# A change to a kernel

A Trainium2 kernel in raw Bass. Each change is traced through the code before it is run; then its result is given, and at the end why.

## The inputs

From the reference program:

~~~python
kernel_name = 'mk_lm_tower_d1_tok_ids256_r4_a6d926'
~~~

The reference program's inputs, by name, type and shape:

~~~text
x: int32 [8, 512]
mask_BSS_b0_1: bool [8, 512, 512]
fside_BSS_rel_dist: float32 [8, 512, 512]
L0_tok_atom_embed: float32 [100, 64]
L0_tok_neighbor_embed: float32 [100, 64]
L0_tok_w_rd: float32 [64]
L0_tok_w1: float32 [128, 64]
L0_tok_b1: float32 [64]
L0_tok_gamma: float32 [64]
L0_tok_beta: float32 [64]
L0_tok_w2: float32 [64, 64]
L0_tok_b2: float32 [64]
L0_attn_Wq_comp: float32 [64, 64]
L0_attn_Wkv_comp: float32 [64, 64]
L0_attn_Wqc: float32 [64, 48]
L0_attn_Wqr: float32 [64, 16]
L0_attn_Wkc: float32 [64, 48]
L0_attn_Wkr: float32 [64, 16]
L0_attn_Wv: float32 [64, 64]
L0_ffn_Wq_pk: float32 [64, 512]
L0_ffn_pk_keys: float32 [2, 64, 8, 32]
L0_ffn_Wq: float32 [64, 512]
L0_ffn_keys_table: float32 [32768, 64]
L0_ffn_values_table: float32 [32768, 64]
L0_ffn_Wo: float32 [512, 64]
~~~

## The kernel

This version passes the check below. Parts that the changes do not touch are left out, as marked.

~~~python
import concourse.bass as bass
from concourse import mybir
from contextlib import ExitStack
F32 = mybir.dt.float32
BF16 = mybir.dt.bfloat16
U32 = mybir.dt.uint32
U8 = mybir.dt.uint8
ALU = mybir.AluOpType
ACT = mybir.ActivationFunctionType
AX = mybir.AxisListType
P = 128
NB, T, D = 8, 512, 64
NT = T // P
H = 8
DH = 2
GH = H - DH
NK = 64
TOPK = 16
LANES = 2 * H
SLOTS = 4
EPS = 1e-5
LOW = -3.0e38
STAIR = [(0, 1, 16), (1, 1, 8), (2, 2, 5), (4, 4, 3), (8, 8, 1)]
NCHUNK = NK * NK // P
GROUP = 4
RING = 2
HOTS_AT = 5
# ... lines 28 to 35 stand in the diff
    def __init__(self, plan, full, free, banks):
        self.uses, self.at = {}, {}
        self.full_sem, self.free_sem, self.banks = full, free, banks
        for step, bank in plan:
            self.at[step] = (bank, self.uses.get(bank, 0))
            self.uses[bank] = self.uses.get(bank, 0) + 1
    def bank(self, step):
        return self.banks[self.at[step][0]]
    def full(self, step):
        return self.full_sem[self.at[step][0]]
    def free(self, step):
        return self.free_sem[self.at[step][0]]
    def wait_full(self, eng, b, step):
        bank, n = self.at[step]
        eng.wait_ge(self.full_sem[bank], b * self.uses[bank] + n + 1)
    def wait_free(self, eng, b, step):
        bank, n = self.at[step]
        eng.wait_ge(self.free_sem[bank], b * self.uses[bank] + n + 1)
# ... lines 54 to 88 left out
BACK = attention_plan() + [("out", "O")]
DENSE = [use for d in range(DH) for use in
         [(f"{x}{d},{m}", x) for m in range(NCHUNK) for x in ("L", "D")] + [(f"acc{d}", "A"), (f"kv{d}", "A")]]
RANKS = [("stair0", "L"), ("stair1", "D")] + [(f"log{t}", "A") for t in range(NT)]
def merge(a, b, na=1, nb=1):
    ends = object()
    parts = [[a, next(a), na], [b, next(b), nb]]
    while parts:
        for part in list(parts):
            for _ in range(part[2]):
                yield part[1]
                part[1] = next(part[0], ends)
                if part[1] is ends:
                    parts.remove(part)
                    break
def drain(steps):
    for _ in steps:
        pass
def tower(nc, d, out):
    ctx = ExitStack()
    with ctx:
        def sb(name, shape, dt=F32):
            return ctx.enter_context(nc.sbuf_tensor(name, shape, dt))
        def sem(name):
            return ctx.enter_context(nc.semaphore(name))
# ... lines 114 to 134 left out
        tok = sb("tok", [P, NT, D])
        lnT = sb("lnT", [D, T])
# ... lines 137 to 165 left out
        parts = [sb(f"part{i}", [P, DH, T], BF16) for i in range(3)]
# ... lines 167 to 172 left out
        wgt = sb("wgt", [P, NT, GH * TOPK])
        rows = sb("rows", [P, SLOTS, TOPK, 2 * D])
        kv = sb("kv", [P, NT, H, 2 * D])
        kv_cur = sb("kv_cur", [P, NT, H, 2 * D])
        lnT_mid, lnT_cur = sb("lnT_mid", [D, T]), sb("lnT_cur", [D, T])
        tok_mid, tok_cur = sb("tok_mid", [P, NT, D]), sb("tok_cur", [P, NT, D])
# ... lines 179 to 183 left out
        front = Phase(FRONT, {n: sem("front_full_" + n) for n in names[:5]},
                      {n: sem("front_free_" + n) for n in names[:5]}, banks)
        back = Phase(BACK, {n: sem("back_full_" + n) for n in names[:5]},
                     {n: sem("back_free_" + n) for n in names[:5]}, banks)
        dense = Phase(DENSE, {n: sem("dense_full_" + n) for n in names[5:]},
                      {n: sem("dense_free_" + n) for n in names[5:]}, banks)
        ranks = Phase(RANKS, {n: sem("ranks_full_" + n) for n in names[5:]},
                      {n: sem("ranks_free_" + n) for n in names[5:]}, banks)
        spread_ready = sem("spread_ready")
        hot_ready, hot_used = sem("hot_ready"), sem("hot_used")
        high_done, mid_done, parts_ready = sem("high_done"), sem("mid_done"), sem("parts_ready")
        blocks_in = [sem(f"blocks_in{i}") for i in range(RING)]
        block_used = sem("block_used")
        weights_in, rel_in, adj_in, ids_in = sem("weights_in"), sem("rel_in"), sem("adj_in"), sem("ids_in")
        emb_in = sem("emb_in")
        rel_masked = sem("rel_masked")
        var_ready, rstd_ready, log_done = sem("var_ready"), sem("rstd_ready"), sem("log_done")
        gate_in, gate_exp = sem("gate_in"), sem("gate_exp")
        silu_ready = sem("silu_ready")
        ln_ready = sem("ln_ready")
        qk_ready = sem("qk_ready")
        front_max, front_norm = sem("front_max"), sem("front_norm")
# ... lines 206 to 211 stand in the diff
        tok_ready = sem("tok_ready")
        kv_ready = sem("kv_ready")
        y_out = sem("y_out")
        pe_holds, pool_holds, dve_holds, sp_holds = sem("pe_holds"), sem("pool_holds"), sem("dve_holds"), sem("sp_holds")
        vec = sem("vec")
        NW = 16 * len(w)
        TILES = NT * GH
# ... lines 219 to 222 left out
                dst = w[n][:, :] if n not in HIGH else w[n][D:P, :]
                eng.dma_start(dst, d[n]).then_inc(weights_in, 16)
        def place(c, g):
            t, h = (g % NT, g // NT) if is_last(c) else divmod(g, GH)
# ... lines 227 to 239 stand in the diff
        def _(sp):
            def load(b):
                one = bass.ds(b, 1)
                if not is_first(b):
# ... lines 244 to 247 left out
                if not is_first(b):
# ... lines 249 to 251 left out
            def store(b):
                back.wait_free(sp, b, "out")
                one = bass.ds(b, 1)
                sp.dma_start(out[one, :, :].rearrange("b (t p) n -> p (b t) n", p=P), y[:, :, :]).then_inc(y_out, 16)
            LOADS = NCHUNK // GROUP
            def stream(c):
                for n in range(DH * LOADS):
                    if n >= RING or not is_first(c):
                        sp.wait_ge(block_used, c * DH * NCHUNK + (n - RING + 1) * GROUP)
                    at = (n // LOADS) * NK * NK + (n % LOADS) * GROUP * P
# ... lines 262 to 277 left out
        def _(pool):
# ... lines 279 to 286 left out
            def gather_rows(c):
                for g in range(TILES):
# ... lines 289 to 295 left out
                    at = (h - DH) * TOPK
# ... lines 297 to 304 left out
        def _(pe):
            mm = nc.tensor.matmul
            def transposes(ph, b, step, parts, width):
# ... lines 308 to 310 left out
                for t, a in enumerate(parts):
                    last = nc.tensor.transpose(ph.bank(step)[0:width, t * P:(t + 1) * P], a, w["ident"][:, :])
                last.then_inc(ph.full(step), 1)
            def attend(ph, b, heads, fetch, queries, keys, values, norm, project=None):
                N = heads * NT
                def scores(n):
# ... lines 317 to 320 left out
                    step = f"S{h},{i}"
# ... lines 322 to 325 left out
                def output(h):
                    ph.wait_free(pe, b, f"P{h},{NT - 1}")
                    ph.wait_room(pe, b, f"o{h}")
                    for k in range(NT):
                        last = mm(ph.bank(f"o{h}")[0:D, k * P:], values(h, k), probT[:, k, k * P:],
# ... lines 331 to 345 left out
                def second(n):
# ... lines 347 to 349 left out
                    elif i == 1 and h:
                        output(h - 1)
                    elif i == 2 and h and project is not None:
                        project(h - 1)
                    elif i == 3 and h + 2 < heads:
                        fetch(h + 2, "q")
                yield from attention_steps(heads, first, second, prelude)
            def run_front(b):
                yield
                pe.wait_ge(rel_masked, b + 1)
                for j in range(NT):
                    transposes(front, b, f"rel{j}", [rel[:, t, j * P:(j + 1) * P] for t in range(NT)], P)
                pe.wait_ge(emb_in, b * 64 + 64)
                transposes(front, b, "emb", [emb[:, t, :] for t in range(NT)], P)
                yield
                for j in range(NT):
                    front.wait_free(pe, b, f"rel{j}")
                for j in range(NT):
                    last = mm(front.bank("nbr")[:, :], emb[:, j, :], relT[:, j, :], start=(j == 0), stop=(j == NT - 1))
                last.then_inc(front.full("nbr"), 1)
                yield
                front.wait_free(pe, b, "emb")
                front.wait_free(pe, b, "nbr")
                front.wait_room(pe, b, "h")
                for t in range(NT):
                    last = mm(front.bank("h")[:, t * D:(t + 1) * D], xT[:, t * P:(t + 1) * P], w["w1"][:, :], start=True, stop=True)
                last.then_inc(front.full("h"), 1)
                for _ in range(4):
                    yield
                pe.wait_ge(silu_ready, b + 1)
                transposes(front, b, "silu", [hid[:, t, :] for t in range(NT)], D)
                yield
                front.wait_free(pe, b, "silu")
                front.wait_room(pe, b, "tok")
                for t in range(NT):
                    last = mm(front.bank("tok")[:, t * D:(t + 1) * D], actT[:, t * P:(t + 1) * P], w["w2"][:, :], start=True, stop=True)
                last.then_inc(front.full("tok"), 1)
                yield
                yield
                pe.wait_ge(ln_ready, b * 2 + 1)
                transposes(front, b, "ln1", [hid[:, t, :] for t in range(NT)], D)
                yield
                front.wait_free(pe, b, "ln1")
                front.wait_room(pe, b, "comp")
                mm(front.bank("comp")[:, :], w["wcomp"][:, :], lnT[:, :], start=True, stop=True).then_inc(front.full("comp"), 1)
                yield
                front.wait_free(pe, b, "comp")
                for step, lhs, lo in (("qA", "wq_a", 0), ("qB", "wq_b", 0), ("kA", "wk_a", D), ("kB", "wk_b", D)):
                    front.wait_room(pe, b, step)
                    hold(pe, pe_holds)
                    mm(front.bank(step)[0:D, :], w[lhs][lo:lo + D, :], compT[lo:lo + D, :], start=True, stop=True).then_inc(front.full(step), 1)
                front.wait_room(pe, b, "v")
                hold(pe, pe_holds)
                for t in range(NT):
                    last = mm(front.bank("v")[:, t * D:(t + 1) * D], compT[D:P, t * P:(t + 1) * P], w["wv"][D:P, :], start=True, stop=True)
                last.then_inc(front.full("v"), 1)
                yield
                yield
                pe.wait_ge(qk_ready, b + 1)
                front.wait_free(pe, b, "v")
                yield from attend(front, b, 1, None, lambda h: qT, lambda h: kT, lambda h, k: val[:, k, :], front_norm)
                front.wait_free(pe, b, "o0")
                front.wait_room(pe, b, "att")
                for t in range(NT):
                    last = mm(front.bank("att")[:, t * D:(t + 1) * D], oT[:, t * P:(t + 1) * P], w["ident"][0:D, 0:D], start=True, stop=True)
                last.then_inc(front.full("att"), 1)
                yield
                yield
                pe.wait_ge(ln_ready, b * 2 + 2)
                transposes(front, b, "ln2", [hid[:, t, :] for t in range(NT)], D)
                yield
                front.wait_free(pe, b, "ln2")
                for m in range(4):
                    front.wait_room(pe, b, f"qpk{m}")
                    mm(front.bank(f"qpk{m}")[:, :], w["wpk"][:, m * P:(m + 1) * P], lnT[:, :], start=True, stop=True).then_inc(front.full(f"qpk{m}"), 1)
                yield
                for m in range(4):
                    front.wait_free(pe, b, f"qpk{m}")
                for t in range(NT):
                    for s in range(2):
                        front.wait_room(pe, b, f"sim{t},{s}")
                        for g in range(2):
                            m = 2 * s + g
                            last = mm(front.bank(f"sim{t},{s}")[:, g * 256:(g + 1) * 256], qpkT[:, m, t * P:(t + 1) * P],
                                      w["keys"][:, m * 256:(m + 1) * 256], start=True, stop=True)
                        last.then_inc(front.full(f"sim{t},{s}"), 1)
                    yield
                front.wait_all_free(pe, b)
            def run_back(c):
                src = kv if is_last(c) else kv_cur
                pe.wait_ge(cur_ready, c + 1)
                pe.wait_ge(tok_ready, c + 1)
                mm(back.bank("out")[:, 0:NT * D], w["ident"][:, :], tok_cur[:, :, :].rearrange("p t n -> p (t n)"), start=True, stop=False)
                if not is_last(c):
                    pe.wait_ge(kv_ready, c + 1)
                def fetch(h, what):
                    back.wait_room(pe, c, f"{what}{h}")
                    if what == "q":
                        hold(pe, pe_holds)
                        mm(back.bank(f"q{h}")[0:D, :], w["wq"][:, h * D:(h + 1) * D], lnT_cur[:, :], start=True, stop=True).then_inc(back.full(f"q{h}"), 1)
                        return
                    if is_last(c) and h >= DH:
                        pe.wait_ge(slot_free, c * TILES + (h - DH + 1) * NT + SLOTS)
                    elif is_last(c):
                        dense.wait_free(pe, c, f"kv{h}")
                    transposes(back, c, f"k{h}", [src[:, t, h, :] for t in range(NT)], P)
                def project(h):
                    back.wait_free(pe, c, f"o{h}")
                    for t in range(NT):
                        last = mm(back.bank("out")[:, t * D:(t + 1) * D], oT[:, t * P:(t + 1) * P], w["wo"][:, h * D:(h + 1) * D],
                                  start=False, stop=(h == H - 1 and t == NT - 1))
                    if h == H - 1:
                        last.then_inc(back.full("out"), 1)
# ... lines 463 to 469 stand in the diff
                        if hd == 0:
                            ranks.wait_room(pe, b, f"log{t}")
                        pe.wait_ge(hot_ready, b * NT * DH + t * DH + hd + 1)
                        last = nc.tensor.transpose(ranks.bank(f"log{t}")[:, hd * P:(hd + 1) * P],
                                                   logs[:, hd, :, :].rearrange("p s k -> p (s k)"), w["ident"][:, :])
                        if hd == DH - 1:
                            last.then_inc(ranks.full(f"log{t}"), 1)
                        for a in range(TOPK):
                            last = mm(ranks.bank(f"stair{hd}")[:, t * P:(t + 1) * P], hots[hd][:, a, :], ident16[:, :],
                                      start=(a == 0), stop=(a == TOPK - 1))
                        last.then_inc(hot_used, 1)
                    if t == NT - 1 and k == HOTS_AT + DH + 1:
                        pe.wait_ge(hot_used, b * NT * DH + NT * DH)
                        for hd in range(DH):
                            pe.sem_inc(ranks.full(f"stair{hd}"), 1)
                    if t == NT - 1 and k == TOP_STEPS - 1:
                        ranks.wait_all_free(pe, b)
                    yield
            def run_dense(c):
                pe.wait_ge(parts_ready, c * NT + NT)
                LOADS = NCHUNK // GROUP
                for n in range(DH * NCHUNK + 3):
                    hd, m = divmod(n, NCHUNK)
                    v = n - 2
                    headed = v > 0 and v % NCHUNK == 0
                    if headed:
                        pe.wait_ge(block_used, c * DH * NCHUNK + v)
                        pe.sem_inc(dense.full(f"acc{v // NCHUNK - 1}"), 1)
                    if n < DH * NCHUNK:
                        dense.wait_room(pe, c, f"L{hd},{m}")
                        for i in range(3):
                            last = mm(dense.bank(f"L{hd},{m}")[:, :], spread[:, m, :], parts[i][:, hd, :], start=(i == 0), stop=(i == 2))
                        last.then_inc(dense.full(f"L{hd},{m}"), 1)
                    if headed:
                        done = v // NCHUNK - 1
                        dense.wait_free(pe, c, f"acc{done}")
                        transposes(dense, c, f"kv{done}", [kvT[:, t * P:(t + 1) * P] for t in range(NT)], P)
                    if 0 <= v < DH * NCHUNK:
# ... lines 508 to 511 left out
                        if vm == 0:
                            dense.wait_room(pe, c, f"acc{vh}")
                        dense.wait_free(pe, c, f"D{vh},{vm}")
                        mm(dense.bank(f"acc{vh}")[:, :], block_rows[:, load % RING, k, :], dprob[v % 3][:, :],
                           start=(vm == 0), stop=(vm == NCHUNK - 1)).then_inc(block_used, 1)
                    if n < DH * NCHUNK:
                        dense.wait_room(pe, c, f"D{hd},{m}")
                        mm(dense.bank(f"D{hd},{m}")[:, :], spread[:, m, :], stairT[:, hd, :], start=True, stop=True).then_inc(dense.full(f"D{hd},{m}"), 1)
# ... lines 520 to 534 stand in the diff
            def copy(ph, b, step, dst, src, scale=1.0):
                ph.wait_full(act, b, step)
                fn(dst, src, ACT.Copy, scale=scale).then_inc(ph.free(step), 1)
            def rstd(b, n):
                act.wait_ge(var_ready, b * 3 + n + 1)
                fn(stat[:, 2, :], stat[:, 1, :], ACT.Ln).then_inc(log_done, 1)
                act.wait_ge(log_done, b * 3 + n + 1)
                fn(stat[:, 3, :], stat[:, 2, :], ACT.Exp, scale=-0.5).then_inc(rstd_ready, 1)
            def attend(ph, b, heads, fetch, norm_max):
# ... lines 544 to 560 left out
                def second(n):
# ... lines 562 to 564 left out
                    elif i == 1 and h:
                        copy(ph, b, f"o{h - 1}", oT[:, :], ph.bank(f"o{h - 1}")[0:D, :])
                    elif i == 3 and h + 2 < heads:
                        fetch(h + 2, "q")
                    if 1 <= n <= N:
                        h, i = divmod(n - 1, NT)
                        step = f"P{h},{i}"
                        copy(ph, b, step, probT[:, 0:i + 1, i * P:(i + 1) * P],
                             ph.bank(step)[:, 0:(i + 1) * P].rearrange("p (k q) -> p k q", q=P))
                yield from attention_steps(heads, first, second, prelude)
            def run_front(b):
                yield
                for j in range(NT):
                    copy(front, b, f"rel{j}", relT[:, j, :], front.bank(f"rel{j}")[:, :])
                copy(front, b, "emb", xT[0:D, :], front.bank("emb")[0:D, :])
                yield
                copy(front, b, "nbr", xT[D:P, :], front.bank("nbr")[D:P, :], scale=w["wrd"][D:P, 0:1])
                yield
                yield
                rstd(b, 0)
                yield
                act.wait_ge(gate_in, b + 1)
                fn(gate[:, :, :], hid[:, :, :], ACT.Exp, scale=-1.0).then_inc(gate_exp, 1)
                yield
                yield
                copy(front, b, "silu", actT[:, :], front.bank("silu")[0:D, :])
                yield
                yield
                rstd(b, 1)
                yield
                copy(front, b, "ln1", lnT[:, :], front.bank("ln1")[0:D, :])
                yield
                copy(front, b, "comp", compT[:, :], front.bank("comp")[:, :])
                yield
                copy(front, b, "v", val[:, :, :], front.bank("v")[:, 0:NT * D].rearrange("p (t n) -> p t n", n=D))
                yield
                yield
                yield from attend(front, b, 1, None, front_max)
                yield
                rstd(b, 2)
                yield
                copy(front, b, "ln2", lnT[:, :], front.bank("ln2")[0:D, :])
                yield
                for m in range(4):
                    copy(front, b, f"qpk{m}", qpkT[:, m, :], front.bank(f"qpk{m}")[:, :])
                yield
                for t in range(NT):
# ... lines 612 to 618 stand in the diff
                        fn(fin[:, :, :], fin[:, :, :], ACT.Exp).then_inc(fin_exp, 1)
                    here = slice(t * P, (t + 1) * P)
                    if k == HOTS_AT + DH + 1:
                        ranks.wait_full(act, b, f"log{t}")
                        fn(parts[0][:, :, here], logs_of(t), ACT.Copy).then_inc(high_done, 1)
                    if k == HOTS_AT + DH + 2:
                        ranks.wait_free(act, b, f"log{t}")
                        fn(parts[1][:, :, here], rest[:, :, :], ACT.Copy).then_inc(mid_done, 1)
# ... lines 627 to 641 stand in the diff
                        copy(back, c, f"q{h}", qhT[h % 2][:, :], back.bank(f"q{h}")[0:D, :], scale=D ** -0.5)
                    else:
                        copy(back, c, f"k{h}", khT[h % 2][:, :], back.bank(f"k{h}")[0:D, :])
                yield from attend(back, c, H, fetch, back_max)
            def run_dense(c):
                for n in range(DH * NCHUNK + 3):
                    hd, m = divmod(n, NCHUNK)
                    v = n - 2
                    headed = v > 0 and v % NCHUNK == 0
                    done = v // NCHUNK - 1
                    if headed:
                        copy(dense, c, f"acc{done}", kvT[:, :], dense.bank(f"acc{done}")[:, :])
                    if n < DH * NCHUNK:
                        if n >= 3:
                            act.wait_ge(block_used, c * DH * NCHUNK + n - 2)
                        dense.wait_full(act, c, f"L{hd},{m}")
                        fn(dprob[n % 3][:, :], dense.bank(f"L{hd},{m}")[:, :], ACT.Exp).then_inc(dense.free(f"L{hd},{m}"), 1)
                    if headed:
                        dense.wait_full(act, c, f"kv{done}")
                        if not is_first(c):
                            act.wait_ge(kv_ready, c)
                        for t in range(NT):
                            last = fn(kv[:, t, done, :], dense.bank(f"kv{done}")[:, t * P:(t + 1) * P], ACT.Copy, scale=inv[:, t, done:done + 1])
                        last.then_inc(dense.free(f"kv{done}"), 1)
                    yield
            def keep_kv(c):
                act.wait_ge(slot_free, c * TILES + TILES + SLOTS)
                dense.wait_free(act, c, f"kv{DH - 1}")
                if not is_first(c):
                    back.wait_full(act, c - 1, "out")
                fn(kv_cur[:, :, :, :], kv[:, :, :, :], ACT.Copy).then_inc(kv_ready, 1)
# ... lines 673 to 693 stand in the diff
            steps = [0]
            def mark(ins):
                steps[0] += 1
                ins.then_inc(vec, 1)
                return steps[0]
            def wait(n):
                dve.wait_ge(vec, n)
            def done(ins):
                wait(mark(ins))
            def section_end():
                wait(steps[0])
# ... lines 705 to 707 left out
            def over(a, n):
                return a.unsqueeze(len(a.shape)).to_broadcast(list(a.shape) + [n])
# ... lines 710 to 722 left out
            def attend(ph, b, heads, norm_max, norm):
                N = heads * NT
                def maxima(n):
                    h, i = divmod(n, NT)
                    step = f"S{h},{i}"
                    S = ph.bank(step)
                    ph.wait_full(dve, b, step)
                    done(V.tensor_tensor(S[:, i * P:(i + 1) * P], S[:, i * P:(i + 1) * P], w["causal"][:, :], ALU.add))
                    if n >= 2:
                        ph.wait_free(dve, b, "S%d,%d" % divmod(n - 2, NT))
                    V.tensor_reduce(negmax[:, i % 2:i % 2 + 1], S[:, 0:(i + 1) * P], AX.X, ALU.max, negate=True).then_inc(norm_max, 1)
                def first(n):
                    if n + 1 < N:
                        maxima(n + 1)
                def second(n):
                    if n < N:
                        h, i = divmod(n, NT)
                        j, m = i % 2, (i + 1) * P
                        ph.wait_free(dve, b, f"S{h},{i}")
                        done(V.reciprocal(pinv[:, j:j + 1], psum[:, j:j + 1]))
                        V.tensor_scalar(prob[j][:, 0:m], prob[j][:, 0:m], pinv[:, j:j + 1], None, ALU.mult).then_inc(norm, 1)
                yield from attention_steps(heads, first, second, lambda: maxima(0))
            def run_front(b):
# ... lines 746 to 751 left out
                for t in range(NT):
                    last = V.tensor_tensor(rel[:, t, :], rel[:, t, :], adj[:, t, :], ALU.mult)
# ... lines 754 to 774 left out
                V.tensor_tensor(tok[:, :, :], grid("tok"), tiles(w["b2"][:, :]), ALU.add).then_inc(front.free("tok"), 1)
# ... lines 776 to 804 left out
            def top(b, t, need=0):
# ... lines 806 to 824 left out
                S, B, I = (lambda r: sim[:, t, r * NK:(r + 1) * NK]), (lambda r: best[:, r, :]), (lambda r: besti[:, r, :])
# ... lines 826 to 841 left out
                at = 0
# ... lines 843 to 865 left out
                at = 0
# ... lines 867 to 870 left out
                for hd in range(DH):
                    for a in range(TOPK):
                        mark(V.tensor_scalar(hots[hd][:, a, 0:NK], w["key_iota"][:, 0:NK], bestf[:, hd, a:a + 1], stair[:, hd, a:a + 1],
                                             ALU.is_equal, ALU.mult))
                        last = V.tensor_scalar(hots[hd][:, a, NK:P], w["key_iota"][:, NK:P], bestf[:, H + hd, a:a + 1], float(TOPK - a),
# ... lines 876 to 881 left out
                for h in range(DH, H, 2):
# ... lines 883 to 890 left out
                    at = (h - DH) * TOPK
# ... lines 892 to 897 left out
                mark(V.tensor_copy(inv[:, t, :], fsum[:, 1, 0:DH]))
                done(V.tensor_tensor(wgt[:, t, :].rearrange("p (h s) -> p h s", h=GH), fin[:, DH:H, :], over(fsum[:, 1, DH:H], TOPK), ALU.mult))
                dve.wait_ge(mid_done, b * NT + t + 1)
                V.tensor_tensor(parts[2][:, :, here], rest[:, :, :], parts[1][:, :, here], ALU.subtract).then_inc(parts_ready, 1)
                dve.wait_ge(parts_ready, b * NT + t + 1)
                yield 0
            def run_dense(c):
                for n in range(DH * NCHUNK + 3):
                    if 1 <= n <= DH * NCHUNK:
                        hd, m = divmod(n - 1, NCHUNK)
                        at = dprob[(n - 1) % 3]
                        dense.wait_full(dve, c, f"D{hd},{m}")
                        dense.wait_free(dve, c, f"L{hd},{m}")
# ... lines 911 to 975 stand in the diff
            wide_spread = spread[:, :, :].rearrange("p m (j i) -> p (m j) i", i=NK)
            mark(V.tensor_copy(wide_spread[0:NK, :, :], w["ident"][0:NK, 0:NK].unsqueeze(1).to_broadcast([NK, NK, NK])))
            mark(V.tensor_copy(wide_spread[NK:P, :, :], over(w["ident"][NK:P, NK:P], NK)))
            for _ in run(run_front(0), top(0, 0)):
                pass
            section_end()
            body(0)
            with dve.Fori(1, NB - 1) as c:
                body(c)
            body(NB - 1)
def kernel(**inputs):
# ... lines 987 to 1002 left out
    scale = f(D ** -0.5)
# ... lines 1004 to 1035 left out
~~~

## The check

Each version is built for the chip and then run in the instruction-level simulator with its race detector on. The run must end, and the outputs must be finite and agree with the reference within bounds. A version can fail by a data race, a semaphore race, a deadlock, NaN or inf, wrong values, a read of memory that it has not written, or a refusal by the build. The simulator fills memory that was never written with NaN and refuses most reads of bytes that still belong to an earlier tile.

## Change 1, to the kernel above

~~~diff
--- before.py
+++ after.py
@@ -28,8 +28,7 @@
 TOP_STEPS = HOTS_AT + DH + GH // 2 + 1
 FRONT_DENSE = (1, 2)
 BACK_TOPS = (3, 2)
-PACE_LAST = 9
-PACE_FIRST = 7
+PACE_LAST, PACE_FIRST = [9, 9], [8, 8]
 PACE_AT, PACE = 10, [10, 8]
 NC = sum(na * nb for _, na, nb in STAIR)
 class Phase:
@@ -206,6 +205,7 @@
         back_max, back_norm = sem("back_max"), sem("back_norm")
         fin_ready, fin_exp = sem("fin_ready"), sem("fin_exp")
         idx_ready = sem("idx_ready")
+        scaled = sem("scaled")
         slot_free = sem("slot_free")
         rows_in = [sem(f"rows_in{i}") for i in range(SLOTS)]
         mid_ready, cur_ready = sem("mid_ready"), sem("cur_ready")
@@ -227,13 +227,40 @@
             return t, DH + h
         def is_last(c):
             return isinstance(c, int) and c == NB - 1
+        def is_over(c):
+            return isinstance(c, int) and c == NB
         def is_first(b):
             return isinstance(b, int) and b == 0
         def logs_of(t):
             return ranks.bank(f"log{t}")[:, 0:DH * P].rearrange("p (h n) -> p h n", h=DH)
-        def all_tiles(steps, b):
-            for t in range(NT):
-                yield from steps(b, t)
+        def run(*phases):
+            for phase in phases:
+                yield 0
+                yield from phase
+        def body_steps(c, front, dense, top, back, kept):
+            def next_tops():
+                for t in range(NT):
+                    yield from top(c + 1, t, (t + 1) * GH)
+            def last_back():
+                for k, _ in enumerate(back(c)):
+                    h = (k + 3) // (2 * NT) + 1
+                    yield min(TILES, max(0, (h - DH + 1) * NT))
+            if is_first(c):
+                return run(top(0, 1), top(0, 2), top(0, 3), kept(c), merge(front(c + 1), dense(c), *FRONT_DENSE), next_tops())
+            if is_last(c):
+                return run(kept(c), merge(back(c - 1), dense(c)), kept(c + 1), last_back())
+            return run(kept(c), merge(front(c + 1), dense(c), *FRONT_DENSE), merge(back(c - 1), next_tops(), *BACK_TOPS))
+        def weave(c, others, before, after):
+            pace = PACE_FIRST if is_first(c) else PACE_LAST if is_last(c) else PACE
+            need = next(others)
+            for g in range(TILES):
+                before(c, g)
+                for _ in range(pace[g >= PACE_AT]):
+                    if need is not None and g >= need:
+                        need = next(others, None)
+                after(c, g)
+            while need is not None:
+                need = next(others, None)
         def hold(eng, own):
             eng.sem_inc(own, 1)
         @block.sync
@@ -463,7 +490,7 @@
                 yield from attend(back, c, H, fetch, lambda h: qhT[h % 2], lambda h: khT[h % 2], lambda h, k: src[:, k, h, D:2 * D], back_norm, project)
                 project(H - 1)
                 back.wait_all_free(pe, c)
-            def run_ranks(b, t):
+            def run_ranks(b, t, need=0):
                 for k in range(TOP_STEPS):
                     if HOTS_AT <= k - 1 < HOTS_AT + DH:
                         hd = k - 1 - HOTS_AT
@@ -520,15 +547,14 @@
                     yield
                 dense.wait_all_free(pe, c)
             pe.wait_ge(weights_in, NW)
+            def body(c):
+                drain(body_steps(c, run_front, run_dense, run_ranks, run_back, lambda c: iter([0])))
             drain(run_front(0))
-            drain(all_tiles(run_ranks, 0))
-            drain(merge(run_front(1), run_dense(0), *FRONT_DENSE))
-            drain(all_tiles(run_ranks, 1))
+            drain(run_ranks(0, 0))
+            body(0)
             with pe.Fori(1, NB - 1) as c:
-                drain(merge(run_front(c + 1), run_dense(c), *FRONT_DENSE))
-                drain(merge(run_back(c - 1), all_tiles(run_ranks, c + 1), *BACK_TOPS))
-            drain(merge(run_back(NB - 2), run_dense(NB - 1)))
-            drain(run_back(NB - 1))
+                body(c)
+            body(NB - 1)
         @block.scalar
         def _(act):
             fn = nc.scalar.activation
@@ -612,7 +638,7 @@
                     for s in range(2):
                         copy(front, b, f"sim{t},{s}", sim[:, t, s * 512:(s + 1) * 512], front.bank(f"sim{t},{s}")[:, :])
                     yield
-            def run_ranks(b, t):
+            def run_ranks(b, t, need=0):
                 for k in range(TOP_STEPS):
                     if k == HOTS_AT + 1:
                         act.wait_ge(fin_ready, b * NT + t + 1)
@@ -627,15 +653,17 @@
                         if t == NT - 1:
                             for hd in range(DH):
                                 copy(ranks, b, f"stair{hd}", stairT[:, hd, :], ranks.bank(f"stair{hd}")[:, :])
-                    yield
-            def keep(c):
+                    yield need if k == HOTS_AT + DH - 1 else 0
+            def kept(c):
                 if not is_first(c):
                     act.wait_ge(mid_ready, c)
                     fn(lnT_cur[:, :], lnT_mid[:, :], ACT.Copy).then_inc(cur_ready, 1)
                     act.wait_ge(cur_ready, c)
-                front.wait_free(act, c, "ln2")
-                fn(lnT_mid[:, :], lnT[:, :], ACT.Copy).then_inc(mid_ready, 1)
-                act.wait_ge(mid_ready, c + 1)
+                if not is_over(c):
+                    front.wait_free(act, c, "ln2")
+                    fn(lnT_mid[:, :], lnT[:, :], ACT.Copy).then_inc(mid_ready, 1)
+                    act.wait_ge(mid_ready, c + 1)
+                yield 0
             def run_back(c):
                 def fetch(h, what):
                     if what == "q":
@@ -673,21 +701,24 @@
             load_weights(act, order[1::2])
             act.wait_ge(weights_in, NW)
             drain(run_front(0))
-            drain(all_tiles(run_ranks, 0))
-            keep(0)
-            drain(merge(run_front(1), run_dense(0), *FRONT_DENSE))
-            drain(all_tiles(run_ranks, 1))
+            def scale(c, g):
+                t, h = place(c, g)
+                if h == DH:
+                    act.wait_ge(parts_ready, c * NT + t + 1)
+                act.wait_ge(rows_in[g % SLOTS], (c * (TILES // SLOTS) + g // SLOTS + 1) * 16 * TOPK)
+                for s in range(TOPK):
+                    at = (h - DH) * TOPK + s
+                    last = fn(rows[:, g % SLOTS, s, :], rows[:, g % SLOTS, s, :], ACT.Copy, scale=wgt[:, t, at:at + 1])
+                last.then_inc(scaled, 1)
+            def body(c):
+                if not is_first(c):
+                    keep_kv(c - 1)
+                weave(c, body_steps(c, run_front, run_dense, run_ranks, run_back, kept), scale, lambda c, g: None)
+            drain(run_ranks(0, 0))
+            body(0)
             with act.Fori(1, NB - 1) as c:
-                keep_kv(c - 1)
-                keep(c)
-                drain(merge(run_front(c + 1), run_dense(c), *FRONT_DENSE))
-                drain(merge(run_back(c - 1), all_tiles(run_ranks, c + 1), *BACK_TOPS))
-            keep_kv(NB - 2)
-            keep(NB - 1)
-            drain(merge(run_back(NB - 2), run_dense(NB - 1)))
-            act.wait_ge(mid_ready, NB)
-            fn(lnT_cur[:, :], lnT_mid[:, :], ACT.Copy).then_inc(cur_ready, 1)
-            drain(run_back(NB - 1))
+                body(c)
+            body(NB - 1)
         @block.vector
         def _(dve):
             V = nc.vector
@@ -911,65 +942,27 @@
                         V.scalar_tensor_tensor(at[:, :], dense.bank(f"D{hd},{m}")[:, :], float(TOPK) + 0.5, at[:, :],
                                                ALU.is_gt, ALU.mult).then_inc(dense.free(f"D{hd},{m}"), 1)
                     yield 0
-            def combine(c, g, between):
+            def combine(c, g):
                 t, h = place(c, g)
-                slot = rows[:, g % SLOTS, :, :]
                 if g == 0 and not is_first(c):
                     dve.wait_ge(kv_ready, c)
-                dve.wait_ge(rows_in[g % SLOTS], (c * (TILES // SLOTS) + g // SLOTS + 1) * 16 * TOPK)
-                n = mark(V.tensor_tensor(slot, slot, over(wgt[:, t, (h - DH) * TOPK:(h - DH + 1) * TOPK], 2 * D), ALU.mult))
-                between()
-                wait(n)
-                V.tensor_reduce(kv[:, t, h, :], slot.rearrange("p s n -> p n s"), AX.X, ALU.add).then_inc(slot_free, 1)
-            def keep(c):
+                dve.wait_ge(scaled, c * TILES + g + 1)
+                V.tensor_reduce(kv[:, t, h, :], rows[:, g % SLOTS, :, :].rearrange("p s n -> p n s"), AX.X, ALU.add).then_inc(slot_free, 1)
+            def kept(c):
                 if not is_first(c):
                     V.tensor_copy(tok_cur[:, :, :], tok_mid[:, :, :]).then_inc(tok_ready, 1)
                     dve.wait_ge(tok_ready, c)
-                done(V.tensor_copy(tok_mid[:, :, :], tok[:, :, :]))
+                if not is_over(c):
+                    done(V.tensor_copy(tok_mid[:, :, :], tok[:, :, :]))
+                yield 0
             def run_back(c):
-                if is_last(c):
-                    for k, _ in enumerate(attend(back, c, H, back_max, back_norm)):
-                        yield max(0, ((k + 3) // (2 * NT) + 1 - DH + 1) * NT) if (k + 3) // (2 * NT) + 1 < H else TILES
-                else:
-                    yield from attend(back, c, H, back_max, back_norm)
+                yield from attend(back, c, H, back_max, back_norm)
                 back.wait_full(dve, c, "out")
                 dve.wait_ge(y_out, c * 16 + 16)
                 V.tensor_copy(y[:, :, :], back.bank("out")[:, 0:NT * D].rearrange("p (t n) -> p t n", n=D)).then_inc(back.free("out"), 1)
-            def weave(c, others, pace):
-                need = [next(others)]
-                def step(g):
-                    if need[0] is not None and g >= need[0]:
-                        need[0] = next(others, None)
-                for g in range(TILES):
-                    def between():
-                        for _ in range(pace(g)):
-                            step(g)
-                    combine(c, g, between)
-                while need[0] is not None:
-                    step(TILES)
+            def body(c):
+                weave(c, body_steps(c, run_front, run_dense, top, run_back, kept), lambda c, g: None, combine)
                 section_end()
-            def run(*parts):
-                for part in parts:
-                    yield 0
-                    yield from part
-            def next_tops(c):
-                for t in range(NT):
-                    yield from top(c + 1, t, (t + 1) * GH)
-            def body(c):
-                if is_first(c):
-                    weave(c, run(top(0, 1), top(0, 2), top(0, 3), kept(c), merge(run_front(c + 1), run_dense(c), *FRONT_DENSE),
-                                 next_tops(c)), lambda g: PACE_FIRST)
-                elif is_last(c):
-                    weave(c, run(kept(c), merge(run_back(c - 1), run_dense(c)), last_back(c)), lambda g: PACE_LAST)
-                else:
-                    weave(c, run(kept(c), merge(run_front(c + 1), run_dense(c), *FRONT_DENSE),
-                                 merge(run_back(c - 1), next_tops(c), *BACK_TOPS)), lambda g: PACE[0] if g < PACE_AT else PACE[1])
-            def kept(c):
-                keep(c)
-                yield 0
-            def last_back(c):
-                V.tensor_copy(tok_cur[:, :, :], tok_mid[:, :, :]).then_inc(tok_ready, 1)
-                yield from run_back(c)
             V.memset(y[:, :, :], 0.0).then_inc(slot_free, SLOTS)
             dve.wait_ge(weights_in, NW)
             mark(V.tensor_copy(ident16[:, :], w["ident"][:, :]))
~~~

### Trace

**1. Hunks in order.**
- Constants: `PACE_LAST, PACE_FIRST = [9, 9], [8, 8]` become lists.
- One new semaphore, `scaled`.
- Shared `run`, `body_steps`, `weave` and `is_over`; `all_tiles` is removed.
- PE: `run_ranks` takes `need`; the program becomes `drain(body_steps(...))`.
- ACT: `run_ranks` yields `need` after k = HOTS_AT+DH-1 = 6; `keep` becomes `kept`; new `scale` touches `rows`, `wgt`, `rows_in`, `parts_ready`, `scaled`; its work is now woven.
- DVE: `combine` loses its multiply and its `rows_in` wait, waits on `scaled`, and runs after the paced steps; `last_back` moves out.

**2. Python level.** `pace[g >= PACE_AT]` indexes a two-element list with a bool, which is valid for all three constants. The parameters `front`, `back`, `dense` of `body_steps` shadow the Phase objects only inside it, where the callables are wanted. Calling a generator function emits nothing until it is iterated, so `kept(c + 1)` in `run(...)` is emitted at its turn. No name is left dangling: DVE's opening `run(run_front(0), top(0, 0))` finds the shared `run`.

**3. PE order.** Old: ranks(0) for all t, front(1) with dense(0), ranks(1). New: ranks(0,0), then body 0: ranks(0,1..3), the same merge, ranks(1,0..3). Middle: front(c+1) with dense(c), then back(c-1) with ranks(c+1). Last: back(6) with dense(7), then back(7). The sequence is identical, since `drain` ignores yielded values.

**4. Is the new ACT operand legal?** `fn(rows[:, g % SLOTS, s, :], rows[...], ACT.Copy, scale=wgt[:, t, at:at+1])` has 128 elements per partition, F32, and a [128,1] scale. The Trainium skill's ScalarE page allows a per-partition pointer scale. `at` runs from (h-2)*16 to at most 5*16+15 = 95, inside GH*TOPK = 96. Input and output are the same bytes, element for element. Legal.

**5. Rows: who orders gather, scale and reduce?** ACT waits `rows_in[g % SLOTS]` at `(c*6 + g//4 + 1)*256`. For c=0: g=0 gives 256, g=4 gives 512 on slot 0, g=23 gives 1536 on slot 3. These are the removed DVE values, the full count for sixteen DMAs of 16. The sixteenth activation increments `scaled`; the skill calls ScalarE a strict FIFO queue, and its completion-attached increment follows the earlier fifteen. DVE waits `c*24 + g + 1`: 1 first, 24 at the end of c=0, 192 at the end of c=7, matching one increment per tile. The reduce increments `slot_free`, so the slot is released after both the ACT writes and the DVE read. The pool-side wait is left out, but its signal still follows the last use.

**6. Is `wgt` written before ACT reads it?** DVE issues `done(V.tensor_tensor(wgt[:, t, :]...))`, and only later the subtract with `.then_inc(parts_ready, 1)`. ACT waits `c*NT + t + 1` when `h == DH`. For ordinary c that is g = 0, 6, 12, 18 with t = 0..3, the first use of each t. For the last c, `t = g % NT`, `h = DH + g//NT`, so g = 0..3 cover t = 0..3. Every first read is preceded by its wait.

**7. Can DVE overwrite `wgt` for c+1 while ACT still reads it?** `top(c+1, t, (t+1)*GH)` is gated at 6, 12, 18, 24. The advance happens at `g >= need`, and by then `combine(need-1)` has waited `scaled >= c*24 + need`, meaning all reads of tile t are complete. For need=24 the final drain loop runs after combine 23. The exact DVE line yielding `need` is left out, but the write is in the closing step, and the parameter has that use. Ordered.

**8. Can ACT and DVE deadlock?** ACT order: scale(g), steps(g). DVE order: steps(g), combine(g). ACT scale(g) needs gather g, which needs combine(g-4); that needs scale(g-4), already issued. DVE steps(g) may need ACT steps(g), which lie behind scale(g). ACT steps(g) may need DVE steps(g), behind combine(g-1), needing scale(g-1). Each edge goes back to something earlier if the two step streams stay aligned.

**9. Are they aligned?** PE and ACT `run_front` agree by yields: silu after 7, ln1 after 10, attend after 14, then two yields to ln2, one to qpk, one to four sims. Dense has 67 iterations everywhere. Ranks have TOP_STEPS = 5+2+3+1 = 11 yields; the DVE `top` shows two `hd` steps, three `h` pairs and a closing `yield 0`, consistent with 11. Its first part and the DVE front yields are left out. `kept` yields once on every engine.

**10. Does ACT's gate meet DVE's?** ACT does the fin exponent at k=6, then yields `need`, so k=8 (log copy) and k=9 (mid) follow the gate. If DVE gated before its `fin_ready`, ACT could stall ahead of the scale that opens DVE's gate. That line is left out. The value HOTS_AT+DH-1 is the last `hots` step, just before the `for h in range(DH, H, 2)` steps that prepare the gather data. Nothing printed contradicts a match.

**11. First body pacing.** Is tile t=1 ranked on ACT before scale(0,6) waits `parts_ready >= 2`? Tiles g=0..5 give 48 advances; three tops take about 3*(11+1) = 36. Top 1 is emitted well before on both engines, and DVE ends it behind combine 0 alone. No cycle.

**12. Last body.** At c=7, `need` is `min(24, max(0, (h-1)*4))` with `h = (k+3)//8 + 1`: k=5 gives 4, k=13 gives 8, h=8 is capped to 24. The old DVE formula gives the same. PE waits `slot_free` at `7*24 + (h-1)*4 + 4` before transposing k of head h. ACT's copy of that k is now gated too, so scales 0..need-1 precede it. ACT's exact fetch step is left out, but without gating ACT would block early; the gate was applied to it.

**13. `kept` edges.** ACT `kept(8)`: waits `mid_ready` 8 (kept 0..7 supply 8), copies, raises `cur_ready` to 8; back(7) waits 8. DVE `kept(8)` raises `tok_ready` to 8. `is_over(8)` stops both mid copies. The overwrite of `lnT_cur` follows ACT's own copies of all back(6) q results; `tok_cur` follows DVE's wait for back(6) "out".

**14. `kv_ready` on DVE moved behind steps(0).** Does a step write `kv`? Printed DVE steps do not; only `combine` does, and its wait still precedes the reduce. ACT runs `keep_kv(c-1)` before scale(c,0), needing `slot_free` for all combines of c-1, which DVE finishes before body c.

**15. Removed `mark` and `wait(n)`.** The wait covered the in-place multiply, which is gone; `scaled` replaces it for the reduce. Could it also have covered marks of neighbouring steps? Seven to ten steps ran inside each old `combine` before that wait, so steps carry their own waits; `section_end` remains.

**16. Weighing.** The riskiest new access is ACT's read of `wgt` against DVE's later overwrite; `dve.wait_ge(scaled, c * TILES + g + 1)` with the `need` gate closes it. Residual risk is a hang from differing hidden gates or yield counts. The forecast is a pass.

Verdict before the run: it passes the check (chance of passing: 79 in 100).

### Result

The version deadlocked.

~~~text
DeadlockException: Deadlock detected!
simulate(): machine quiescent with 39 timeline(s) still parked — deadlock:
  core 0 I-10072: parked on SemWait { wait: SyncWait { sync_type: semaphore, id: 121, ant_name: Some("dense_full_D"), wait_mode: sem_ge_imm, wait_value: Some(2), wait_reg: None }, receive_overhead_ns: 11 }
  core 0 I-3170: parked on SemWait { wait: SyncWait { sync_type: semaphore, id: 105, ant_name: Some("front_free_T"), wait_mode: sem_ge_imm, wait_value: Some(13), wait_reg: None }, receive_overhead_ns: 29 }
  core 0 I-7347: parked on SemWait { wait: SyncWait { sync_type: semaphore, id: 165, ant_name: Some("rows_in1"), wait_mode: sem_ge_imm, wait_value: Some(768), wait_reg: None }, receive_overhead_ns: 8 }
[cut]
~~~

## Trying a fix

The message, cut after three entries, parks ACT at `rows_in1` 768, which is scale(0,9), PE at `front_free_T` 13, and DVE at `dense_full_D` 2, which is D0,1. ACT's `run_front` and `run_dense` use a bare `yield`, so `merge` hands None to `weave`, which reads None as exhausted. At the merge's first None ACT stops stepping and only scales. Its `rel` copies never come, PE likely waits for them, D0,1 is never issued, and DVE cannot reach the combine that frees slot 1. The change's ACT call of `weave` set this off; printed DVE steps yield 0. None must mean only exhaustion. Every source of `weave` passes through `run`, so turning None into 0 there covers all bare yields, left-out ones included, and keeps real gates.

~~~diff
--- before.py
+++ after.py
@@ -237,5 +237,6 @@
             for phase in phases:
                 yield 0
-                yield from phase
+                for need in phase:
+                    yield need or 0
         def body_steps(c, front, dense, top, back, kept):
             def next_tops():
~~~

With 0 in place of None, ACT keeps advancing through the merge of front and dense at the pace that DVE uses, so its copies reach PE and D0,1 follows. Values such as 6 or 24 pass unchanged, and PE ignores them all. The risk is what the early stop hid: a different yield count or gate position in the left-out DVE `top`, or a race on `wgt` or `rows`. The printed waits look consistent, so a pass is likely. Chance of passing: 85 in 100.

The patched version passed the check.

The run confirms that without `None` the version ends, with right values and no race reported; it was not run on a chip. The patch cures the fault in `run` and gives up no overlap or part of the change. Other places to mend are ACT's bare `yield`s themselves, or `weave`, with an end marker of its own, as `ends` in `merge`, and `None` read as 0; the marker alone would not do, since Python refuses `g >= need` when `need` is `None`. That PE waits for the `rel` copies was marked as likely.

## Why change 1 failed

The deciding rule is the code's own: `need = next(others, None)` and `while need is not None` make `None` the end marker, and a bare `yield` produces that same value. PE's bare `yield`s are harmless, because `drain` ignores values; that also protected ACT in the first kernel, where DVE alone was woven. A chip would hang too: the ACT copies that raise the frees PE's front waits for are not in the program, and the other waits stand behind PE.

The trace in hindsight. Step 9 went wrong. "PE and ACT `run_front` agree by yields" and "Dense has 67 iterations everywhere" count yields but never ask what they yield. Step 2 found names and generators sound without comparing the yielded values with `need is not None`. Step 3 noted that `drain` ignores values on PE, yet did not ask what happens on ACT, which the change moves from `drain` to `weave`.

The printed code shows it: ACT's `run_front` opens with a bare `yield`, DVE's `run_dense` ends with `yield 0`, and the change itself wrote `yield need if ... else 0` into ACT's `run_ranks` and `yield 0` into `kept`.

Step 8's acyclic order held only under an alignment that step 9 wrongly granted. Steps 12 and 13 assumed that ACT's last body is emitted in full; its `run_dense` yields `None`, so in the failing version `kept(c + 1)`, which step 2 called "emitted at its turn", and the final back pass are never emitted on ACT. In the patched version they are.

To carry over. When a generator moves from a consumer that discards its values to one that reads them, check every yielded value against that consumer's end marker; a bare `yield` gives `None` and here silently dropped the rest of one engine's woven steps.
